# A change to a kernel

A Trainium2 kernel in raw Bass. Each change is traced through the code before it is run; then its result is given, and at the end why.

## The inputs

The reference program's inputs, by name, type and shape:

~~~text
x: float32 [4, 512, 128]
cond_1024: float32 [4, 128]
ctx_1024: float32 [4, 77, 128]
L0_xcond_attn1_wq: float32 [128, 1024]
L0_xcond_attn1_wk: float32 [128, 1024]
L0_xcond_attn1_wv: float32 [128, 1024]
L0_xcond_attn1_wo: float32 [1024, 128]
L0_xcond_attn1_bo: float32 [128]
L0_xcond_attn2_wq: float32 [128, 1024]
L0_xcond_attn2_wk: float32 [128, 1024]
L0_xcond_attn2_wv: float32 [128, 1024]
L0_xcond_attn2_wo: float32 [1024, 128]
L0_xcond_attn2_bo: float32 [128]
L0_xcond_ff_w1: float32 [128, 1024]
L0_xcond_ff_b1: float32 [1024]
L0_xcond_ff_w2: float32 [512, 128]
L0_xcond_ff_b2: float32 [128]
L0_xcond_norm1_w: float32 [128, 256]
L0_xcond_norm1_b: float32 [256]
L0_xcond_norm2_w: float32 [128, 256]
L0_xcond_norm2_b: float32 [256]
L0_xcond_norm3_w: float32 [128, 256]
L0_xcond_norm3_b: float32 [256]
L0_ffn_ln_g: float32 [128]
L0_ffn_ln_b: float32 [128]
L0_ffn_Wq: float32 [128, 1024]
L0_ffn_Wk: float32 [128, 1024]
L0_ffn_Wv: float32 [128, 1024]
L0_ffn_q_scale: float32 [16, 1, 64]
L0_ffn_k_scale: float32 [16, 1, 64]
L0_ffn_Wo: float32 [1024, 128]
L0_ffn_gate_w: float32 [128, 8]
L0_ffn_gate_b: float32 [8]
L0_ffn_w1: float32 [8, 128, 512]
L0_ffn_b1: float32 [8, 512]
L0_ffn_w2: float32 [8, 512, 128]
L0_ffn_b2: float32 [8, 128]
L1_xcond_W: float32 [128, 128]
L1_xcond_kernel: float32 [256, 384]
L1_xcond_recurrent_kernel: float32 [128, 384]
L1_xcond_bias: float32 [384]
L1_ffn_gate_w: float32 [8, 128]
L1_ffn_w1: float32 [8, 128, 512]
L1_ffn_w2: float32 [8, 512, 128]
~~~

## The kernel

This version passes the check below. Parts that the changes do not touch are left out, as marked.

~~~python
import math
from contextlib import ExitStack
import concourse.bass as bass
from concourse import mybir
F32 = mybir.dt.float32
BF16 = mybir.dt.bfloat16
U32 = mybir.dt.uint32
ALU = mybir.AluOpType
ACT = mybir.ActivationFunctionType
AX = mybir.AxisListType
P = 128
B = 4
S = 512
NT = S // P
CTX = 77
CPAD = 96
NP = 8
HD = 64
E = 8
FC = 4
TOPK = 2 * S // E
EPS, EPS_L2 = 1e-5, 1e-12
# ... lines 23 to 29 stand in the diff
LATE = {"masks": 2 * P, "ones_half": P, "cond_t": B, "norm_w": 6 * P, "norm_b": 6, "ctx_t": B * CPAD, "ctx_k": 3 * P,
        "bo1_rows": P, "bo2_rows": P, "ffb2_rows": P, "ln_cols": 2, "g_rows": P, "b_rows": P, "qk_gain": 2 * NP,
        "gate_w": E, "gate_b_rows": E, "gw2": E, "w_t": P, "k_ctx": 3 * P, "r_w": 4 * P, "x_w": 3 * P,
        "bias_rows": 3 * P, "is_key": 3, "numbers": TOPK}
class Counted:
    def __init__(self, sem):
        self.sem, self.base = sem, 0
def layer_norm(nc, ln, name, src, eps_sb, ident, rows_out=None, cols_out=None, scale=None, shift=None,
               add_to=None, gain_rows=None, bias_rows=None, per=NT, at=0, ahead=None):
    n_tiles = B * per
    with ExitStack() as ctx:
        def sb(n, shape):
            return ctx.enter_context(nc.sbuf_tensor(f"{name}_{n}", shape, F32))
        stats, mv = sb("stats", [P, n_tiles, 6]), sb("mv", [P, n_tiles, 2])
        std, rstd = sb("std", [P, n_tiles]), sb("rstd", [P, n_tiles])
        xn = rows_out if gain_rows is None and rows_out is not None else sb("xn", [P, n_tiles, P])
        tp = [ctx.enter_context(nc.psum_tensor(f"{name}_tp{b}", [P, S], F32)) for b in range(B)] if cols_out else None
        block = ctx.enter_context(nc.Block())
        def wait(eng, what, n):
            eng.wait_ge(ln[what].sem, n + ln[what].base)
        if ahead is not None:
            @block.sync
            def _(sp):
                ahead(sp)
        @block.vector
        def _(dve):
# ... lines 56 to 63 left out
            dve.reciprocal(rstd[:], std[:]).then_inc(ln["rstd"].sem, 1)
# ... lines 65 to 78 left out
        def _(act):
            wait(act, "aggr", 1)
            act.activation(std[:], mv[:, :, 1], ACT.Sqrt, bias=eps_sb).then_inc(ln["sqrt"].sem, 1)
            if cols_out is not None:
                for b in range(B):
                    wait(act, "turned", b + 1)
                    act.activation(cols_out(b), tp[b][:, 0:per * P], ACT.Identity, bias=shift(b), scale=scale(b))
# ... lines 86 to 105 left out
def attention(nc, spent, name, h_cols, y, wqkv, wo, weights, ident, out_bias=None, masks=None, norm=None, q_scale=1.0, on_pool=None, then=None):
    causal = masks is not None
    U = 2 * NT
# ... lines 109 to 116 left out
    with ExitStack() as ctx:
        def sb(n, shape, dt=F32):
            return ctx.enter_context(nc.sbuf_tensor(f"{name}_{n}", shape, dt))
        def pb(n):
            return ctx.enter_context(nc.psum_tensor(f"{name}_{n}", [P, S], F32))
        def sem(n):
            return cleared(nc, spent, f"{name}_{n}")
# ... lines 124 to 127 left out
        negmax, total, rtotal = sb("negmax", [P, U]), sb("total", [P, U]), sb("rtotal", [P, U])
        sc = [pb(f"sc{i}") for i in range(4)]
        pt = [pb(f"pt{i}") for i in range(2)]
        ot, vb = pb("ot"), pb("vb")
        s_pq, s_pk, s_pv = sem("pq"), sem("pk"), sem("pv")
        s_qe, s_ke, s_ve = sem("qe"), sem("ke"), sem("ve")
        s_sc, s_max, s_exp, s_rt, s_pn = sem("sc"), sem("max"), sem("exp"), sem("rt"), sem("pn")
# ... lines 135 to 165 left out
        def _(pe):
            def project_qk(it, pair, b):
                wait_positive(pe, s_w, pair * 16 + 16)
                wait_positive(pe, s_exp, it * U - 2)
# ... lines 170 to 177 left out
            def square_sums(it):
                wait_positive(pe, s_exp, it * U)
# ... lines 180 to 192 left out
            def scores(it, n):
                for j in range(2):
# ... lines 195 to 198 left out
                    else:
                        wait_positive(pe, s_exp, it * U + u - 3)
# ... lines 201 to 263 left out
            def turn_rows(b):
                pe.wait_ge(s_nrows, b + 1)
                pe.wait_ge(s_exp, NP * B * U)
# ... lines 267 to 275 left out
        def _(act):
# ... lines 277 to 287 left out
            def norms(it):
                for i in range(2):
                    wait_positive(act, s_ss, it * 2 + i + 1)
                    wait_positive(act, (s_qe, s_ke)[i], it)
                    act.activation(rnorm[:, i, :], sc[2 + i][:], ACT.Ln, bias=eps_l2[i],
# ... lines 293 to 295 left out
            def exponentials(it, u):
                wait_positive(act, s_max, it * U + u + 1)
                act.activation(probs[:, u % 4, 0:keys(u // 2)], sc[u % 4][:, 0:keys(u // 2)], ACT.Exp,
                               bias=negmax[:, u:u + 1], accum_out=total[:, u:u + 1]).then_inc(s_exp, 1)
# ... lines 300 to 342 left out
            for b in range(B):
                act.wait_ge(s_nturn, b + 1)
                act.activation(cols_out(b), sc[b][:], ACT.Identity, bias=shift(b), scale=scale(b))
        @block.vector
        def _(dve):
            def maximum(it, u):
                wait_positive(dve, s_sc, it * U + u + 1)
                dve.tensor_reduce(negmax[:, u:u + 1], sc[u % 4][:, 0:keys(u // 2)], axis=AX.X, op=ALU.max,
                                  negate=True).then_inc(s_max, 1)
            def normalise(it, u):
                wait_positive(dve, s_exp, it * U + u + 1)
                dve.reciprocal(rtotal[:, u:u + 1], total[:, u:u + 1]).then_inc(s_rt, 1)
                wait_positive(dve, s_rt, it * U + u + 1)
                row = probs[:, u % 4, 0:keys(u // 2)]
                dve.tensor_scalar(row, row, rtotal[:, u:u + 1], None, ALU.mult).then_inc(s_pn, 1)
# ... lines 358 to 416 left out
            else:
                dve.tensor_tensor(y[:], y[:], out_bias.rearrange("p (a d) -> p a d", a=1).broadcast_to([P, B * NT, P]),
# ... lines 419 to 427 left out
def first_causal(nc, spent, name, h_cols, y, wqkv, wo, weights, ident, masks, norm, q_scale, kc, vc):
# ... lines 429 to 433 left out
    with ExitStack() as ctx:
        def sb(n, shape, dt=F32):
            return ctx.enter_context(nc.sbuf_tensor(f"{name}_{n}", shape, dt))
        def pb(n):
            return ctx.enter_context(nc.psum_tensor(f"{name}_{n}", [P, S], F32))
        def sem(n):
            return cleared(nc, spent, f"{name}_{n}")
# ... lines 441 to 444 left out
        negmax, total, rtotal = sb("negmax", [P, 2 * B]), sb("total", [P, 2 * B]), sb("rtotal", [P, 2 * B])
        qk, sc = [pb(f"qk{i}") for i in range(2)], [pb(f"sc{j}") for j in range(2)]
        ss, vb, pt, ot = pb("ss"), pb("vb"), pb("pt"), pb("ot")
# ... lines 448 to 451 left out
        s_sc, s_max, s_exp, s_rt, s_pn, s_pt, s_pte = (sem(n) for n in ("sc", "max", "exp", "rt", "pn", "pt", "pte"))
# ... lines 453 to 464 left out
        def _(pe):
# ... lines 466 to 483 left out
            def scores(it, j):
                pe.wait_ge(s_qe, it + 1)
                pe.wait_ge(s_ke, it + 1)
                wait_positive(pe, s_exp, (it - 1) * 2 * B + (j + 1) * B)
# ... lines 488 to 542 left out
        def _(act):
# ... lines 544 to 549 left out
            def norms(it):
                for i in range(2):
                    act.wait_ge(s_ss, it * 2 + i + 1)
                    wait_positive(act, (s_qe, s_ke)[i], it)
                    act.activation(rnorm[:, i, :], ss[:], ACT.Ln, bias=eps_l2[i], scale=(q_scale ** -2, 1.0)[i]).then_inc(s_ln, 1)
                    act.wait_ge(s_ln, it * 2 + i + 1)
                    act.activation(rnorm[:, i, :], rnorm[:, i, :], ACT.Exp, scale=-0.5).then_inc(s_rn, 1)
            def exponentials(it, j):
                act.wait_ge(s_max, it * 2 + j + 1)
                wait_positive(act, s_pt, (it - 1) * 2 + j + 1)
                wait_positive(act, s_rt, (it - 1) * 2 + j + 1)
                for b in range(B):
                    u = j * B + b
                    act.activation(probs[:, j, b, :], sc[j][:, place(b)], ACT.Exp, bias=negmax[:, u:u + 1],
                                   accum_out=total[:, u:u + 1]).then_inc(s_exp, 1)
# ... lines 565 to 573 left out
        def _(pool):
            for it in range(NP):
                for j in range(2):
                    pool.wait_ge(s_rt, it * 2 + j + 1)
                    pool.tensor_tensor(probs[:, j, :, :], probs[:, j, :, :],
                                       rtotal[:, j * B:(j + 1) * B].rearrange("p (b a) -> p b a", a=1).broadcast_to([P, B, P]), ALU.mult)\
                        .then_inc(s_pn, 1)
        @block.vector
        def _(dve):
            def maximum(it, j):
                dve.wait_ge(s_sc, it * 2 + j + 1)
                wait_positive(dve, s_exp, (it - 1) * 2 * B + (j + 1) * B)
                dve.tensor_reduce(negmax[:, j * B:(j + 1) * B], per_batch(sc[j]), axis=AX.X, op=ALU.max, negate=True).then_inc(s_max, 1)
            def reciprocals(it, j):
                dve.wait_ge(s_exp, it * 2 * B + (j + 1) * B)
                wait_positive(dve, s_pn, (it - 1) * 2 + j + 1)
                dve.reciprocal(rtotal[:, j * B:(j + 1) * B], total[:, j * B:(j + 1) * B]).then_inc(s_rt, 1)
# ... lines 591 to 643 left out
def context_attention(nc, spent, name, h_cols, y, keys, outs, s_outs, ident, out_bias, then, ahead, x, x_bias):
    H = 2 * NP
    NTT = B * NT
    HALF = H // 2 * CTX
    CHUNKS = -(-H * CTX // P)
    with ExitStack() as ctx:
        def sb(n, shape):
            return ctx.enter_context(nc.sbuf_tensor(f"{name}_{n}", shape, F32))
        def sem(n):
            return cleared(nc, spent, f"{name}_{n}")
        probs, probs_t = sb("probs", [P, 3, CHUNKS * P]), sb("probs_t", [P, 2, CHUNKS, P])
        top, total, rtotal = sb("top", [P, 2, H // 2]), sb("total", [P, 2, H // 2]), sb("rtotal", [P, 2, H // 2])
        shifted = sb("shifted", [P, 2, HALF])
        sc = [ctx.enter_context(nc.psum_tensor(f"{name}_sc{i}", [P, 2 * BANK], F32)) for i in range(2)]
        pt = [ctx.enter_context(nc.psum_tensor(f"{name}_pt{i}", [P, BANK], F32)) for i in range(3)]
        po = ctx.enter_context(nc.psum_tensor(f"{name}_po", [P, BANK], F32))
        s_sc, s_top, s_shift, s_exp, s_total, s_rt, s_pn, s_pt, s_pte, s_po, s_y, s_y0, s_pad = (
            sem(n) for n in ("sc", "top", "shift", "exp", "total", "rt", "pn", "pt", "pte", "po", "y", "y0", "pad"))
# ... lines 662 to 671 left out
        def scored(u):
            return sc[u % 2][:].rearrange("p (k w) -> p k w", w=BANK)[:, :, 0:4 * CTX].rearrange("p k (h s) -> p k h s", s=CTX)
        def heads(t):
            return t.rearrange("p (h s) -> p h s", s=CTX)
        def banks(t):
            return t.rearrange("p (k h s) -> p k h s", k=2, s=CTX)
        def half_of(u):
            return probs[:, u // 2 % 3, u % 2 * HALF:(u % 2 + 1) * HALF]
        def turned(b):
            return sc[b // 2][:, b % 2 * BANK:(b % 2 + 1) * BANK]
        @block.tensor
        def _(pe):
            def scores(i):
                for half in range(2):
                    u = 2 * i + half
                    wait_positive(pe, s_shift, u - 1)
                    for k in range(2):
                        h = half * H // 2 + k * H // 4
                        last = pe.matmul(sc[u % 2][:, k * BANK:k * BANK + 4 * CTX], h_cols[:, i * P:(i + 1) * P],
# ... lines 691 to 729 left out
        def _(act):
            act.preload_act_table_set("natural_log_exp_and_others")
            for i in range(NTT + 2):
                if i < NTT:
                    for u in (2 * i, 2 * i + 1):
                        act.wait_ge(s_shift, u + 1)
                        wait_positive(act, s_pt, 3 * (i - 3) + 3)
                        act.activation(half_of(u), shifted[:, u % 2, :], ACT.Exp).then_inc(s_exp, 1)
# ... lines 738 to 744 left out
            for b in range(B):
                act.wait_ge(s_nturn, b + 1)
                act.activation(cols_out(b), turned(b), ACT.Identity, bias=shift(b), scale=scale(b))
        @block.gpsimd
        def _(pool):
            pool.memset(probs[:, :, H * CTX:CHUNKS * P], 0.0).then_inc(s_pad, 1)
            pool.tensor_tensor(x[:], x[:], x_bias.rearrange("p (a d) -> p a d", a=1).broadcast_to([P, NTT, P]), ALU.add)
# ... lines 752 to 758 left out
            for u in range(2 * NTT):
                if u in (2 * NT + 8, 4 * NT + 8):
                    deviations(u // (2 * NT) - 2)
                pool.wait_ge(s_rt, u + 1)
                row = heads(half_of(u))
                pool.tensor_tensor(row, row, rtotal[:, u % 2, :].rearrange("p (h a) -> p h a", a=1).broadcast_to([P, H // 2, CTX]),
# ... lines 765 to 768 left out
        def _(dve):
# ... lines 770 to 772 left out
            def shift(u):
                dve.wait_ge(s_top, u + 1)
                wait_positive(dve, s_exp, u - 1)
                by_head = top[:, u % 2, :].rearrange("p (k h a) -> p k h a", k=2, a=1).broadcast_to([P, 2, H // 4, CTX])
                dve.tensor_tensor(banks(shifted[:, u % 2, :]), scored(u), by_head, ALU.subtract).then_inc(s_shift, 1)
            def totals(u):
                dve.wait_ge(s_exp, u + 1)
                dve.tensor_reduce(total[:, u % 2, :], heads(half_of(u)), axis=AX.X, op=ALU.add).then_inc(s_total, 1)
            def reciprocals(u):
                dve.wait_ge(s_total, u + 1)
                wait_positive(dve, s_pn, u - 1)
                dve.reciprocal(rtotal[:, u % 2, :], total[:, u % 2, :]).then_inc(s_rt, 1)
# ... lines 785 to 804 left out
            def add_bias(b):
                out = y[:, b * NT:(b + 1) * NT, :]
                dve.tensor_tensor(out, out, out_bias.rearrange("p (a d) -> p a d", a=1).broadcast_to([P, NT, P]), ALU.add).then_inc(s_y0, 1)
# ... lines 808 to 828 left out
def feed_forward(nc, spent, h_cols, x, y, weights):
    with ExitStack() as ctx:
        def sb(n, shape):
            return ctx.enter_context(nc.sbuf_tensor(f"ff_{n}", shape, F32))
        def pb(n):
            return ctx.enter_context(nc.psum_tensor(f"ff_{n}", [P, S], F32))
        def sem(n):
            return cleared(nc, spent, f"ff_{n}")
        w1_sb, b1_sb, w2_sb, s_w = weights
        gate, hidden = sb("gate", [P, 2, S]), sb("hidden", [P, FC, S])
        up, gt, down = [pb("up0"), pb("up1")], [pb("gt0"), pb("gt1")], pb("down")
# ... lines 840 to 860 left out
        def _(act):
            act.wait_ge(s_w, 48)
            with act.Fori(0, B) as b:
                for f in range(FC):
# ... lines 865 to 867 left out
                    act.activation(gate[:, f % 2, :], gt[f % 2][:], ACT.Gelu, bias=b1_sb[:, FC + f:FC + f + 1])\
# ... lines 869 to 886 left out
def first_experts(nc, spent, name, h_cols, acc, gates, w1, w2, weights):
    w1_sb, w2_sb, b1_sb, s_w, s_b1 = weights
    RING = len(s_w)
    with ExitStack() as ctx:
        def pb(n):
            return ctx.enter_context(nc.psum_tensor(f"{name}_{n}", [P, S], F32))
        def sem(n):
            return cleared(nc, spent, f"{name}_{n}")
        hidden = ctx.enter_context(nc.sbuf_tensor(f"{name}_hidden", [P, 2, FC, S], F32))
        up, down = [pb("up0"), pb("up1")], [pb("down0"), pb("down1")]
# ... lines 897 to 927 left out
        def _(act):
            act.wait_ge(s_b1, 16)
            for n in range(E * FC):
# ... lines 931 to 933 left out
                act.activation(hidden[:, e % 2, f, :], up[n % 2][:], ACT.Gelu_apprx_tanh, bias=b1_sb[:, e, f:f + 1]).then_inc(s_gelu, 1)
# ... lines 935 to 944 left out
def best_experts(nc, name, h_cols, h_rows, x, gw, ident, numbers, known, scratch, w1, w2, out, s_out):
    UNITS, RING = E * B, 8
    with ExitStack() as ctx:
        def sb(n, shape, dt=F32):
            return ctx.enter_context(nc.sbuf_tensor(f"{name}_{n}", shape, dt))
        def pb(n):
            return ctx.enter_context(nc.psum_tensor(f"{name}_{n}", [P, S], F32))
        def sem(n):
            return ctx.enter_context(nc.semaphore(f"{name}_{n}"))
        shifted, expd, probs = (sb(n, [P, B, E]) for n in ("shifted", "expd", "probs"))
        top, total, rtotal = (sb(n, [P, B]) for n in ("top", "total", "rtotal"))
# ... lines 956 to 964 left out
        turned, up, down, sums = ([pb(f"{n}{k}") for k in range(2)] for n in ("turned", "up", "down", "sums"))
        s_w, s_fetch = [sem(f"w{k}") for k in range(2)], [sem(f"fetch{k}") for k in range(RING)]
        s_added = [sem(f"added{k}") for k in range(B // 2)]
        (s_copy, s_fill, s_lg, s_step, s_exp, s_tiles, s_tp, s_best, s_places, s_float, s_lists, s_merge, s_slots, s_turn, s_tokens, s_up, s_gelu,
         s_down, s_result, s_numbers, s_spread, s_sums, s_summed) = (
            sem(n) for n in ("copy", "fill", "lg", "step", "exp", "tiles", "tp", "best", "places", "float", "lists", "merge", "slots", "turn", "tokens",
# ... lines 971 to 1016 left out
        def _(pe):
            def fill_in(n):
                for _ in range(n):
                    pe.matmul(sums[0][:], fill[:, 0:P], fill[:], start=True, stop=True)
# ... lines 1021 to 1044 left out
            for r in range(4, TOPK // 8):
                pe.wait_ge(s_best, r)
                fill_in(2)
# ... lines 1048 to 1051 left out
            fill_in(14)
# ... lines 1053 to 1073 left out
        def _(act):
            act.wait_ge(s_step, 2)
            act.activation(expd[:], shifted[:], ACT.Exp).then_inc(s_exp, 1)
# ... lines 1077 to 1081 left out
        def _(dve):
            def spread_of(x):
                return x[:].rearrange("p (t a) -> p t a", a=1).broadcast_to([P, B, E])
# ... lines 1085 to 1108 left out
            dve.wait_ge(s_exp, 1)
            dve.tensor_reduce(total[:], expd[:], axis=AX.X, op=ALU.add).then_inc(s_step, 1)
            dve.wait_ge(s_step, 3)
            dve.reciprocal(rtotal[:], total[:]).then_inc(s_step, 1)
            dve.wait_ge(s_step, 4)
            dve.tensor_tensor(probs[:], expd[:], spread_of(rtotal), ALU.mult).then_inc(s_tiles, 1)
# ... lines 1115 to 1154 left out
def gating(nc, name, h_cols, gates, gw, gb_rows, ident, acc, b2, per=NT):
    NTT = B * per
    with ExitStack() as ctx:
        def sb(n, shape):
            return ctx.enter_context(nc.sbuf_tensor(f"{name}_{n}", shape, F32))
        def pb(n):
            return ctx.enter_context(nc.psum_tensor(f"{name}_{n}", [P, S], F32))
        def sem(n):
            return ctx.enter_context(nc.semaphore(f"{name}_{n}"))
        logits, shifted = sb("logits", [P, NTT, E]), sb("shifted", [P, NTT, E])
        expd = sb("expd", [P, NTT, E])
        top, total, rtotal = sb("top", [P, NTT]), sb("total", [P, NTT]), sb("rtotal", [P, NTT])
        lg = pb("lg")
        tp = [pb(f"tp{i}") for i in range(4)]
        s_lg, s_step, s_exp, s_g, s_tp, s_ev, s_mm = (sem(n) for n in ("lg", "step", "exp", "g", "tp", "ev", "mm"))
# ... lines 1170 to 1187 left out
        def _(act):
            act.wait_ge(s_step, 3)
            act.activation(expd[:], shifted[:], ACT.Exp).then_inc(s_exp, 1)
        @block.vector
        def _(dve):
# ... lines 1193 to 1200 left out
            if gb_rows is not None:
                bias = gb_rows.rearrange("p (a e) -> p a e", a=1).broadcast_to([P, NTT, E])
                mine(dve.tensor_tensor(logits[:], raw, bias, ALU.add))
# ... lines 1204 to 1206 left out
            def spread(x):
                return x.rearrange("p (t a) -> p t a", a=1).broadcast_to([P, NTT, E])
            mine(dve.tensor_tensor(shifted[:], logits[:], spread(top[:]), ALU.subtract))
            dve.wait_ge(s_exp, 1)
            mine(dve.tensor_reduce(total[:], expd[:], axis=AX.X, op=ALU.add))
            mine(dve.reciprocal(rtotal[:], total[:]))
            dve.tensor_tensor(g3, expd[:], spread(rtotal[:]), ALU.mult).then_inc(s_g, 1)
            dve.wait_ge(s_tp, 1)
            for b in range(B):
                last = dve.tensor_copy(gates_t[:, b * per * P:(b + 1) * per * P], tp[b][0:E, 0:per * P])
            last.then_inc(s_ev, 1)
            dve.wait_ge(s_mm, 1)
            for b in range(B):
                dve.tensor_copy(acc[:, b * NT:b * NT + per, :], tp[b][:, 0:per * P].rearrange("p (t d) -> p t d", d=P))
def recurrence_tables(nc, name, ctx_t, ctx_k, w_t, k_ctx, bias_rows, is_key, score_w, gate_w):
    with ExitStack() as ctx:
        s_mm = ctx.enter_context(nc.semaphore(f"{name}_mm"))
        ps = [ctx.enter_context(nc.psum_tensor(f"{name}_ps{i}", [P, BANK], F32)) for i in range(4)]
        block = ctx.enter_context(nc.Block())
        @block.tensor
        def _(pe):
            pe.matmul(ps[0][:, 0:B * CPAD], w_t, ctx_t, start=True, stop=True).then_inc(s_mm, 1)
            for k in range(3):
                pe.matmul(ps[1 + k][:, 0:3 * P], ctx_k[:, k * P:(k + 1) * P], k_ctx, start=True, stop=True)\
                  .then_inc(s_mm, 1)
        @block.vector
        def _(dve):
            dve.wait_ge(s_mm, 1)
            dve.tensor_copy(score_w, ps[0][:, 0:B * CPAD])
            for k in range(3):
                dve.wait_ge(s_mm, 2 + k)
# ... lines 1238 to 1248 stand in the diff
            return ctx.enter_context(nc.sbuf_tensor(f"gru_{n}", [P, w], dt))
        def pb(n):
            return ctx.enter_context(nc.psum_tensor(f"gru_{n}", [P, BANK], F32))
        def sem(n):
            return ctx.enter_context(nc.semaphore(f"gru_{n}"))
        def tile(n, *shape):
            return ctx.enter_context(nc.sbuf_tensor(f"bg_{n}", [P, *shape], F32))
        def late_sem(n):
            return ctx.enter_context(nc.semaphore(f"bg_{n}"))
        h0, states = sb("h0", B), sb("states", 2 * 3 * B)
        p_t = sb("p_t", 3 * B)
        negmax, rtotal = sb("negmax", 1), sb("rtotal", 1)
        own = sb("own", 4 * 64)
        pre_r, pre_z, th_r, c_in = sb("pre_r", 32), sb("pre_z", 32), sb("th_r", 64), sb("c_in", 64)
# ... lines 1263 to 1275 stand in the diff
        w1, b1, w2, wqkv, wo, kc, vc, masks, qk_gain, gw, gb_rows, b2 = (later[n] for n in (
            "w1", "b1", "w2", "wqkv", "wo", "kc", "vc", "masks", "qk_gain", "gate_w", "gate_b_rows", "b2"))
        bk_in, bk_pair, bk_turn, bk_out = pb("bg_in"), [pb("bg_pair0"), pb("bg_pair1")], pb("bg_turn"), pb("bg_out")
        RING = 3
        w1_sb, w2_sb, b1_sb = tile("w1", RING, FC * P), tile("w2", RING, FC, P), tile("b1", E, FC)
        u, sq, hid = tile("u", 3, S), tile("sq", 2, S), tile("hid", 2, S)
        half_gates = tile("half_gates", B * NT * E)
        s_w = [late_sem(f"w{i}") for i in range(RING)]
        s_b1, s_up, s_bu, s_bsq, s_poly, s_arg, s_bth, s_hid, s_down, s_acc = (
            late_sem(n) for n in ("b1", "up", "u", "sq", "poly", "arg", "th", "hid", "down", "acc"))
        xn = tile("xn", B, P)
        stats, mv, var, rstd, nshift, power = (tile(n, *k) for n, k in (
            ("stats", (B, 6)), ("mv", (B, 2)), ("var", (B,)), ("rstd", (B,)), ("shift", (B,)), ("power", (B,))))
        logits, shifted, expd, gate = (tile(n, B, E) for n in ("logits", "shifted", "expd", "gate"))
        LISTS, UNITS, ROUNDS = NT - 1, E * B, TOPK // 8
        choice_probs, choice_shifted = (sq[:, 0, LISTS * UNITS * i:LISTS * UNITS * (i + 1)].rearrange("p (t e) -> p t e", e=E) for i in range(2))
        choice_top, choice_sum, choice_rsum = (sq[:, 1, LISTS * B * i:LISTS * B * (i + 1)] for i in range(3))
        ranked = [u[0:UNITS, i, 0:LISTS * P] for i in range(2)]
        best, best_up, places_up = (hid[0:UNITS, 0, TOPK * i:TOPK * (i + 1)] for i in range(3))
        places = ctx.enter_context(nc.sbuf_tensor("bg_places", [UNITS, TOPK], U32))
        s_hturn, s_hadd, s_jcols, s_clogits, s_cstep, s_cexp, s_cturn, s_cbest, s_cplaces, s_crev, s_clists, s_ctaken = (
            late_sem(n) for n in ("hturn", "hadd", "jcols", "clogits", "cstep", "cexp", "cturn", "cbest", "cplaces", "crev", "clists", "ctaken"))
        known_gate, known_token = later["known"]
        top, gsum, rgsum = (tile(n, B) for n in ("top", "gsum", "rgsum"))
        gates_t = ctx.enter_context(nc.sbuf_tensor("bg_gates_t", [E, B * P], F32))
# ... lines 1301 to 1316 left out
        C, U = E * FC, NP * B
# ... lines 1318 to 1386 left out
        def _(sp):
# ... lines 1388 to 1397 left out
            sp.dma_start(h0[:], h0_t).then_inc(s_load, 16)
# ... lines 1399 to 1408 left out
        def _(pe):
            def fill_in(n, bank):
                pe.matmul(bank[:, 2 * P:2 * P + n], fill[:, 0:P], fill[:, 0:n], start=True, stop=True)
            def gate_products(bank, lo, hi):
                for k in range(3):
                    for c in range(4):
                        last = pe.matmul(bank[32 * c:32 * c + B, 0:hi - lo], p_t[:, B * k:B * k + B],
                                         gate_w[:, k, GATE_ALL * c + lo:GATE_ALL * c + hi], start=k == 0, stop=k == 2,
                                         tile_position=(0, 32 * c))
                return last
# ... lines 1419 to 1588 left out
                        busy = True
                for at, g in gating_at(t, 5):
                    gate_logits(at, g)
                    busy = True
                for at, g in gating_at(t, 8):
                    turn_gates(at, g)
                    busy = True
                for at, g in gating_at(t, 9):
                    gate_biases(at, g)
                    busy = True
                for g in history_at(t, 0):
                    turn_history(g)
                    busy = True
                for at, do in ((CHOICE, choice_logits), (CHOICE + 7, turn_choice), (TURN, turn_lists)):
                    if t == at:
                        do()
                        busy = True
                return busy
            pe.wait_ge(s_init, n_init)
            for t in range(S):
                busy = t and after_gates(t - 1)
                wait_positive(pe, s_prez, t)
                wait_positive(pe, s_xt, t // P)
                for c in range(4):
                    pe.matmul(ps_own[32 * c:32 * c + B, 0:96], x_t[:, B * t:B * (t + 1)], x_w[:, c, :], start=True, stop=False,
                              tile_position=(0, 32 * c), skip_group_check=True)
# ... lines 1615 to 1621 stand in the diff
                                     start=True, stop=True, tile_position=(0, 32 * b))
                last.then_inc(s_score, 1)
                for k in range(3):
                    for b in range(B):
                        last = pe.matmul(ps_t[32 * b:32 * b + 32, B * k:B * k + B], score_w[:, b, 32 * k:32 * k + 32], state(t),
                                         start=False, stop=True, tile_position=(0, 32 * b), skip_group_check=True)
                last.then_inc(s_turnedmm, 1)
                for c in range(4):
                    last = pe.matmul(ps_own[32 * c:32 * c + B, :], state(t), h_w[:, c, :], start=False, stop=True,
# ... lines 1631 to 1637 stand in the diff
        @block.scalar
        def _(act):
            def unit_input(g, n, m):
                act.wait_ge(s_up, m + 1)
                wait_positive(act, s_hid, m - 2)
                if n == 0:
                    act.wait_ge(s_val, g * U)
                act.activation(u[:, m % 3, :], bk_in[:], ACT.Identity, bias=b1_sb[:, n // FC, n % FC:n % FC + 1]).then_inc(s_bu, 1)
            def square(g, n, m):
                act.wait_ge(s_bu, m + 1)
                wait_positive(act, s_bth, m - 1)
                act.activation(sq[:, m % 2, :], u[:, m % 3, :], ACT.Square).then_inc(s_bsq, 1)
            def tangent(g, n, m):
                act.wait_ge(s_arg, m + 1)
                wait_positive(act, s_hid, m - 1)
                if n < 2:
                    act.wait_ge(s_add, g * U)
                act.activation((bk_turn, bk_out)[m % 2][:], sq[:, m % 2, :], ACT.Tanh).then_inc(s_bth, 1)
            def normalise(at, norm, j):
                act.wait_ge(s_rstd, 4 * at + 4)
                act.activation(normed(norm)[:, j, :], source(norm)[:, j, :], ACT.Identity, bias=nshift[:, j:j + 1],
                               scale=rstd[:, j:j + 1]).then_inc(s_norm, 1)
            def take_rows(at, norm):
                g, which = norm
                act.wait_ge(s_turn, 1 + sum(w != "h" for _, w in NORMS[:at]))
                if which == "g":
                    act.activation(tokens[:, :, g * P:(g + 1) * P], bk_turn[:].rearrange("p (b t) -> p b t", t=P), ACT.Identity,
                                   bias=bias, scale=gain).then_inc(s_cols, 1)
# ... lines 1666 to 1699 left out
            def exponentials(g, n, m, j):
                act.wait_ge(s_amax, 2 * m + j + 1)
                wait_positive(act, s_apt, 2 * (m - 1) + j + 1)
                act.activation(probs[:, j, 0:(g + 1) * P], bk_pair[j][:, 0:(g + 1) * P], ACT.Exp, bias=amax[:, j:j + 1],
# ... lines 1704 to 1763 left out
            act.wait_ge(s_init, n_init)
            act.wait_ge(s_b1, 16)
            act.activation(cand[:], th_r[:, 0:32], ACT.Exp).then_inc(s_table, 1)
            act.wait_ge(s_table, 1)
            for t in range(S):
                act.wait_ge(s_max, t + 1)
                act.wait_ge(s_turnedmm, t + 1)
                act.activation(p_t[:], ps_t, ACT.Exp, bias=negmax[:, 0:1]).then_inc(s_exp, 1)
                after_exp(t)
                act.wait_ge(s_prer, t + 1)
                act.activation(th_r[:, 1:64:2], pre_r[:], ACT.Tanh, scale=0.5).then_inc(s_thr, 1)
                act.wait_ge(s_prez, t + 1)
# ... lines 1776 to 1779 left out
                act.activation(factors[:, 2:3 * B:3], th_z_t[:, 0:B], ACT.Copy, bias=0.5, scale=-0.5).then_inc(s_onez, 1)
                after_candidate(t)
        @block.gpsimd
        def _(pool):
# ... lines 1784 to 1837 left out
            pool.wait_ge(s_init, n_init)
            for t in range(S):
                pool.wait_ge(s_h, t + 1)
                pool.tensor_tensor(terms[:, 0:3 * B].rearrange("p (b k) -> p b k", k=3)[:, :, 1:3],
                                   state(t).rearrange("p (b a) -> p b a", a=1).broadcast_to([P, B, 2]),
# ... lines 1843 to 1849 left out
        def _(dve):
# ... lines 1851 to 1881 left out
            def spread_rows(of):
                return of[:].rearrange("p (t a) -> p t a", a=1).broadcast_to([P, B, E])
            def gate_bias(at, g):
                dve.wait_ge(s_lg, at + 1)
                dve.tensor_tensor(logits[:], bk_pair[1][:, 0:B * E].rearrange("p (t e) -> p t e", e=E),
                                  gb_rows.rearrange("p (a e) -> p a e", a=1).broadcast_to([P, B, E]), ALU.add).then_inc(s_gstep, 1)
# ... lines 1888 to 1896 left out
            def gate_reciprocals(at, g):
                dve.wait_ge(s_gstep, 6 * at + 4)
                dve.reciprocal(rgsum[:], gsum[:]).then_inc(s_gstep, 1)
# ... lines 1900 to 1910 left out
            def scale_rows(g, n, m):
# ... lines 1912 to 1914 left out
                dve.tensor_tensor(rows[:].rearrange("p (h d) -> p h d", d=HD), bk_in[:, 0:2 * P].rearrange("p (h d) -> p h d", d=HD),
                                  rn[:].rearrange("p (h a) -> p h a", a=1).broadcast_to([P, 4, HD]), ALU.mult).then_inc(s_rows, 1)
# ... lines 1917 to 1933 left out
            def spread_choice(of):
                return of.rearrange("p (t a) -> p t a", a=1).broadcast_to([P, LISTS * B, E])
# ... lines 1936 to 1946 left out
            def choice_reciprocals():
                dve.wait_ge(s_cstep, 3)
                dve.reciprocal(choice_rsum, choice_sum).then_inc(s_cstep, 1)
# ... lines 1950 to 2015 left out
                    statistics(at, norm, 3)
                for at, norm in norms_at(t, 1):
                    moments(at, norm, 2)
                    moments(at, norm, 3)
                for first, do in ((6, gate_maximum), (7, gate_sums), (8, gate_product)):
                    for at, g in gating_at(t, first):
                        do(at, g)
                for g in history_at(t, 1):
                    add_states(g)
                for at, do in ((CHOICE + 1, choice_maximum), (CHOICE + 2, choice_shift), (CHOICE + 4, choice_sums), (CHOICE + 5, choice_reciprocals),
                               (CHOICE + 6, choice_product), (CHOICE + 8, take_choice), (TURN + 1, take_lists)):
                    if t == at:
                        do()
                for step, do in enumerate((round_maximum, round_replace, round_index)):
                    for r in round_at(t, step):
                        do(r)
                if REVERSE <= t < REVERSE + 8:
                    reverse_eights(t - REVERSE)
            dve.memset(power[:], -0.5).then_inc(s_init, 1)
            dve.memset(inverse[:], -1.0).then_inc(s_init, 1)
            dve.tensor_scalar(q_gain10[:], qk_gain[:, 0:NP], QK_SCALE, None, ALU.mult).then_inc(s_init, 1)
            dve.memset(th_r[:], 0.0).then_inc(s_init, 1)
            dve.memset(terms[:], 0.0).then_inc(s_init, 1)
            dve.memset(factors[:, 0:3 * B:3], 0.0)
            dve.memset(factors[:, 1:3 * B:3], 1.0).then_inc(s_init, 1)
            dve.memset(signs[:, 0:2 * B:2], -1.0)
# ... lines 2042 to 2050 stand in the diff
            dve.tensor_scalar(halved, halved, 0.5, None, ALU.mult).then_inc(s_init, 1)
            dve.wait_ge(s_init, n_init)
            dve.wait_ge(s_load, 16)
            dve.tensor_copy(state(0), h0[:]).then_inc(s_h, 1)
            for t in range(S):
                before_maximum(t)
                dve.wait_ge(s_score, t + 1)
                dve.tensor_reduce(negmax[:], ps_s[:, 0:CTX], axis=AX.X, op=ALU.max, negate=True).then_inc(s_max, 1)
# ... lines 2059 to 2066 stand in the diff
                                         op0=ALU.mult, op1=ALU.add).then_inc(s_prer, 1)
                dve.wait_ge(s_cmm, t + 1)
                dve.scalar_tensor_tensor(out=own[:, 193:256:2], in0=ps_c, scalar=rtotal[:, 0:1], in1=own[:, 64:128:2],
                                         op0=ALU.mult, op1=ALU.add).then_inc(s_u, 1)
                dve.wait_ge(s_zmm, t + 1)
                dve.scalar_tensor_tensor(out=pre_z[:], in0=ps_z, scalar=rtotal[:, 0:1], in1=own[:, 128:192:2],
                                         op0=ALU.mult, op1=ALU.add).then_inc(s_prez, 1)
                dve.wait_ge(s_thr, t + 1)
                dve.wait_ge(s_u, t + 1)
                dve.tensor_tensor_scan(c_in[:], th_r[:], own[:, 192:256], 0.0, ALU.mult, ALU.add).then_inc(s_cin, 1)
                dve.wait_ge(s_thz, t + 1)
                dve.wait_ge(s_olds, t + 1)
                if t:
                    dve.wait_ge(s_hist, t)
                dve.transpose(th_z_t[:], th_z[:]).then_inc(s_tz, 1)
                dve.wait_ge(s_cand, t + 1)
                dve.transpose(terms[:, 0:96:3], cand[:]).then_inc(s_tc, 1)
                dve.wait_ge(s_tc, t + 1)
                dve.wait_ge(s_onez, t + 1)
                at = (t + 1) % 2 * 3 * B
                dve.tensor_tensor_scan(states[:, at:at + 3 * B], factors[:], terms[:, 0:3 * B], 0.0, ALU.mult, ALU.add)\
                   .then_inc(s_h, 1)
def add_history(nc, x, history, ident):
    with ExitStack() as ctx:
        s_tp = ctx.enter_context(nc.semaphore("hist_tp"))
        tp = ctx.enter_context(nc.psum_tensor("hist_tp", [P, S], F32))
# ... lines 2093 to 2104 left out
def norm_twice(nc, spent, name, x, eps_twice, ident, cols_out, gain, bias, ahead):
    n_tiles = B * NT
    with ExitStack() as ctx:
        def sb(n, shape):
            return ctx.enter_context(nc.sbuf_tensor(f"{name}_{n}", shape, F32))
        def sem(n):
            return cleared(nc, spent, f"{name}_{n}")
        stats, mv = sb("stats", [P, n_tiles, 6]), sb("mv", [P, n_tiles, 2])
        std, rstd, xn = sb("std", [P, n_tiles]), sb("rstd", [P, n_tiles]), sb("xn", [P, n_tiles, P])
        tp = [ctx.enter_context(nc.psum_tensor(f"{name}_tp{b}", [P, S], F32)) for b in range(B)]
# ... lines 2115 to 2120 left out
        def _(dve):
# ... lines 2122 to 2129 left out
            dve.reciprocal(rstd[:], std[:]).then_inc(s_rstd, 1)
# ... lines 2131 to 2143 left out
        def _(act):
            act.wait_ge(s_aggr, 1)
            act.activation(std[:], mv[:, :, 1], ACT.Sqrt, bias=eps_twice, scale=1.0 + EPS).then_inc(s_sqrt, 1)
            for b in range(B):
                act.wait_ge(s_turned, b + 1)
                act.activation(cols_out(b), tp[b][:], ACT.Identity, bias=bias(b), scale=gain(b))
def front(nc, spent, x, y, cols_out, eps, ident, s_late, n_late, narrow, columns, tables, ahead):
# ... lines 2151 to 2153 left out
    with ExitStack() as ctx:
        def sb(n, shape):
            return ctx.enter_context(nc.sbuf_tensor(f"front_{n}", shape, F32))
        def pb(n):
            return ctx.enter_context(nc.psum_tensor(f"front_{n}", [P, BANK], F32))
        def sem(n):
            return cleared(nc, spent, f"front_{n}")
        stats, mv = sb("stats", [P, n_tiles, 6]), sb("mv", [P, n_tiles, 2])
        std, rstd, xn = sb("std", [P, 2, n_tiles]), sb("rstd", [P, 2, n_tiles]), sb("xn", [P, n_tiles, P])
        k_sb, v_sb = sb("k_sb", [P, 2, B, CTX]), sb("v_sb", [P, 2, B, CTX])
        pk, pv, tp = pb("pk"), pb("pv"), [pb("tp0"), pb("tp1")]
        pa, po = [pb("pa0"), pb("pa1")], [pb("po0"), pb("po1")]
# ... lines 2166 to 2169 left out
        context = ctx_cols.rearrange("p (b s) -> p b s", s=CPAD)[:, :, 0:CTX]
        n_out = B * CTX
        def by_key(bank):
            return bank[:, 0:n_out].rearrange("p (b s) -> p b s", s=CTX)
        @block.sync
        def _(sp):
            ahead(sp)
            for h in range(H):
                sp.wait_ge(s_ot, h + 1)
                sp.dma_start(scratch[:, h * CTX:(h + 1) * CTX, :].rearrange("b k n -> k b n"), raw[:, :, h, :]).then_inc(s_raw, 16)
        @block.tensor
        def _(pe):
# ... lines 2182 to 2201 left out
            for pair in range(NP):
# ... lines 2203 to 2214 left out
                for b in range(B):
                    for j in range(2):
                        last = pe.matmul(po[j][0:CTX, b * P:(b + 1) * P], v_sb[HD * j:HD * j + HD, slot, b, :],
# ... lines 2218 to 2224 left out
        def _(act):
            def take_columns(b):
                act.wait_ge(s_turned, b + 1)
                act.wait_ge(s_columns, 1)
                act.activation(cols_out(b), tp[b % 2][:], ACT.Identity, bias=columns_of[:, B + b:B + b + 1],
                               scale=columns_of[:, b:b + 1]).then_inc(s_cols, 1)
            act.wait_ge(s_aggr, 1)
            act.activation(std[:, 0, :], mv[:, :, 1], ACT.Sqrt, bias=eps[0]).then_inc(s_sqrt, 1)
            act.activation(std[:, 1, :], mv[:, :, 1], ACT.Sqrt, bias=eps[1], scale=1.0 + EPS).then_inc(s_sqrt, 1)
            for pair in range(NP):
# ... lines 2235 to 2241 left out
                for j in range(2):
                    act.activation(raw[:, :, 2 * pair + j, :], po[j][0:CTX, :].rearrange("p (b n) -> p b n", n=P), ACT.Copy).then_inc(s_ot, 1)
# ... lines 2244 to 2246 left out
        def _(pool):
            pool.memset(outs[:, :, H * CTX // P, :], 0.0)
# ... lines 2249 to 2252 left out
        def _(dve):
# ... lines 2254 to 2261 left out
            dve.reciprocal(rstd[:], std[:]).then_inc(s_rstd, 1)
# ... lines 2263 to 2282 left out
def program(nc, a, out):
    with ExitStack() as ctx:
# ... lines 2285 to 2307 left out
        cross_keys = cross.enter_context(nc.sbuf_tensor("cross_keys", [P, B, 2 * NP, CTX], F32))
        cross_outs = cross.enter_context(nc.sbuf_tensor("cross_outs", [P, B, -(-2 * NP * CTX // P), P], F32))
        s_outs = cleared(nc, spent, "cross_outs_in")
        scratch = nc.dram_tensor("cross_scratch", (B, 2 * NP * CTX, P), F32).ap()
# ... lines 2312 to 2314 left out
        raw = tabled.enter_context(nc.sbuf_tensor("ctab_raw", [CTX, B, 2 * NP, P], F32))
# ... lines 2316 to 2330 left out
        g_rows = c["g_rows"].rearrange("p (a d) -> p a d", a=1).broadcast_to([P, B * NT, P])
        b_rows = c["b_rows"].rearrange("p (a d) -> p a d", a=1).broadcast_to([P, B * NT, P])
# ... lines 2333 to 2337 left out
        gain, bias = (lambda b: c["ln_cols"][:, 0:1]), (lambda b: c["ln_cols"][:, 1:2])
# ... lines 2339 to 2344 left out
        def load_first(weights, wqkv, wo):
            def load(sp):
                sp.dma_start(weights[0][:], wqkv[0]).then_inc(weights[2], 16)
                sp.dma_start(weights[1][:], wo[0]).then_inc(weights[3], 16)
            return load
# ... lines 2350 to 2356 left out
        def read_outs(pool):
            whole = 2 * NP * CTX // P
            pool.wait_ge(s_raw, 16 * 2 * NP)
            for b in range(B):
                pool.dma_start(cross_outs[:, b, 0:whole, :], scratch[b, 0:whole * P, :].rearrange("(c p) n -> p c n", p=P)).then_inc(s_outs, 16)
                pool.dma_start(cross_outs[0:2 * NP * CTX - whole * P, b, whole, :], scratch[b, whole * P:2 * NP * CTX, :]).then_inc(s_outs, 16)
# ... lines 2363 to 2383 left out
        with ExitStack() as own:
            kc = own.enter_context(nc.sbuf_tensor("keys", [P, NP, B, 3 * P], F32))
            vc = own.enter_context(nc.sbuf_tensor("values", [P, NP, B, 3, P], F32))
            first = own.enter_context(ExitStack())
            weights = pair_weights("causal")
            norm_twice(nc, spent, "ln_ef", x, c["eps"][:, 5:6], ident, by_batch, gain, bias, load_first(weights, a["wqkv3"], a["wo3"]))
# ... lines 2390 to 2393 left out
            moe = own.enter_context(ExitStack())
# ... lines 2395 to 2403 left out
            layer_norm(nc, ln, "ln_g", y, eps, ident, scale=gain, shift=bias, per=HEAD, cols_out=lambda b: h_cols[:, b * S:b * S + HEAD * P],
# ... lines 2405 to 2412 left out
            x_t = own.enter_context(nc.sbuf_tensor("x_t", [P, S * B], F32))
            score_w = own.enter_context(nc.sbuf_tensor("score_w", [P, B, CPAD], F32))
            gate_w = own.enter_context(nc.sbuf_tensor("ctx_gate_w", [P, 3, 4 * GATE_ALL], F32))
# ... lines 2416 to 2420 left out
            recurrence_tables(nc, "tables", c["ctx_t"], c["ctx_k"], c["w_t"], c["k_ctx"],
                              c["bias_rows"], c["is_key"], score_w[:].rearrange("p b s -> p (b s)"), gate_w)
            later = {"h_cols": h_cols[:], "x": x, "y": y, "g_rows": g_rows[:, 0:B, :],
                     "b_rows": b_rows[:, 0:B, :], "gain": c["ln_cols"][:, 0:1], "bias": c["ln_cols"][:, 1:2], "ident": ident,
# ... lines 2425 to 2433 left out
def laid_out(np, i):
# ... lines 2435 to 2444 left out
    for n, w in ((1, "attn1"), (2, "attn2")):
        a[f"bo{n}_rows"] = np.broadcast_to(f[f"{x0}{w}_bo"], (P, P))
# ... lines 2447 to 2455 left out
    a["ffb2_rows"] = np.broadcast_to(f[x0 + "ff_b2"], (P, P))
    a["ln_cols"] = np.stack([f["L0_ffn_ln_g"], f["L0_ffn_ln_b"]], 1)
    a["g_rows"] = np.broadcast_to(f["L0_ffn_ln_g"], (P, P))
    a["b_rows"] = np.broadcast_to(f["L0_ffn_ln_b"], (P, P))
    a["qk_gain"] = np.concatenate([f[f"L0_ffn_{n}_scale"].reshape(NP, P).T for n in "qk"], 1)
    a["gate_w"], a["gate_b_rows"] = f["L0_ffn_gate_w"], np.broadcast_to(f["L0_ffn_gate_b"], (P, E))
# ... lines 2462 to 2464 left out
    ctx_t[:, :, :CTX] = f["ctx_1024"].transpose(2, 0, 1)
# ... lines 2466 to 2471 left out
    a["bias_rows"] = np.broadcast_to(chunks(f["L1_xcond_bias"], [1, 2, 0]).reshape(3 * P), (P, 3 * P))
# ... lines 2473 to 2475 left out
    a["eps"] = np.broadcast_to(np.array([EPS, EPS_L2, 1.0, 0.0, EPS_L2 / QK_SCALE ** 2, EPS ** 2], np.float32), (P, 6))
# ... lines 2477 to 2480 left out
    a["mask_l"] = np.stack([group == b for b in range(B)] + [64 + row >= CTX]).astype(np.float32)
    a["mask_r"] = np.where(np.stack([batch != b for b in range(B)] + [chunk == 2]), -1e30, 0.0).astype(np.float32)
    a["is_key"] = (32 * np.arange(3)[None, :] + row[:, None] < CTX).astype(np.float32)
    a["numbers"] = np.broadcast_to(np.arange(1, TOPK + 1).astype(np.float32), (P, TOPK))
# ... lines 2485 to 2501 left out
~~~

## The check

Each version is built for the chip and then run in the instruction-level simulator with its race detector on. The run must end, and the outputs must be finite and agree with the reference within bounds. A version can fail by a data race, a semaphore race, a deadlock, NaN or inf, wrong values, a read of memory that it has not written, or a refusal by the build. The simulator fills memory that was never written with NaN and refuses most reads of bytes that still belong to an earlier tile. The race detector takes semaphore waits and drains, with what follows from them, as order. Queue order serves between TensorE's matmuls and transposes, except in the row-tile case below; on another engine it does not order a compute instruction's write after an earlier compute instruction's read, whatever the distance. It also counts as data races, when nothing orders them, two engines on one PSUM bank and 32-partition quadrant, reads included; two matmuls from different row tiles of one tiling mode into one bank and quadrant; and two Pool instructions in which different Q7 cores both read or both write the same 16 partitions, the cores being counted from each operand's start partition. A wait on an engine's compute instruction covers its earlier compute instructions. Most reads of SBUF or PSUM bytes last written under another tensor's name are refused, padding included.

## Change 1, to the kernel above

~~~diff
--- before.py
+++ after.py
@@ -23,7 +23,7 @@
 QK_SCALE = 10.0
 BANK = 512
 HEAD = 1
-GATE_C, GATE_Z, GATE_ALL = 34, 66, 98
+GATE_R, GATE_C, GATE_Z, GATE_ALL = 2, 34, 66, 98
 GELU_LINEAR = (2 / math.pi) ** 0.5
 GELU_CUBE = 0.044715 * GELU_LINEAR
 EARLY = {"ident": P, "eps": 6}
@@ -1238,11 +1238,11 @@
                 by_chunk = gate_w[:, k, :].rearrange("p (c g) -> p c g", c=4)
                 bias = bias_rows.rearrange("p (c g) -> p c g", c=4)
                 product = ps[1 + k][:, 0:3 * P].rearrange("p (c g) -> p c g", c=4)
-                dve.scalar_tensor_tensor(out=by_chunk[:, :, 0:32], in0=bias[:, :, 0:32], scalar=is_key[:, k:k + 1],
+                dve.scalar_tensor_tensor(out=by_chunk[:, :, GATE_R:GATE_C], in0=bias[:, :, 0:32], scalar=is_key[:, k:k + 1],
                                          in1=product[:, :, 0:32], op0=ALU.mult, op1=ALU.add)
                 dve.scalar_tensor_tensor(out=by_chunk[:, :, GATE_C:GATE_ALL], in0=bias[:, :, 32:96], scalar=is_key[:, k:k + 1],
                                          in1=product[:, :, 32:96], op0=ALU.mult, op1=ALU.add)
-                dve.tensor_copy(by_chunk[:, :, 32:GATE_C], is_key[:, k:k + 1].rearrange("p (a b) -> p a b", a=1).broadcast_to([P, 4, 2]))
+                dve.tensor_copy(by_chunk[:, :, 0:GATE_R], is_key[:, k:k + 1].rearrange("p (a b) -> p a b", a=1).broadcast_to([P, 4, 2]))
 def recurrence(nc, x_t, score_w, gate_w, h_w, x_w, mask_l, mask_r, h0_t, later):
     with ExitStack() as ctx:
         def sb(n, w, dt=F32):
@@ -1263,13 +1263,13 @@
         th_z, th_z_t, cand, factors, terms = sb("th_z", 32), sb("th_z_t", 32), sb("cand", 32), sb("factors", 3 * B), sb("terms", 96)
         signs = sb("signs", 2 * B)
         fill = sb("fill", 2 * P, BF16)
-        ps_sr, ps_tc, ps_oz = pb("ps_sr"), pb("ps_tc"), pb("ps_oz")
-        ps_s, ps_r, ps_total = ps_sr[:, 0:CTX + 1], ps_sr[:, P:P + GATE_C], ps_sr[:, P + 32:P + 33]
-        ps_t, ps_c = ps_tc[:, 0:3 * B], ps_tc[:, P:P + 32]
+        ps_sc, ps_tr, ps_oz = pb("ps_sc"), pb("ps_tr"), pb("ps_oz")
+        ps_s, ps_c, ps_totals = ps_sc[:, 0:CTX + 1], ps_sc[:, P:P + 32], ps_sc[:, 192:192 + GATE_R]
+        ps_t, ps_r = ps_tr[:, 0:3 * B], ps_tr[:, P:P + 32]
         ps_own, ps_z = ps_oz[:, 0:P], ps_oz[:, P:P + 32]
-        (s_init, s_load, s_table, s_score, s_turnedmm, s_ownmm, s_rmm, s_cmm, s_zmm, s_max, s_exp, s_rt, s_own, s_prer, s_thr, s_prez,
+        (s_init, s_load, s_table, s_score, s_turnedmm, s_ownmm, s_total, s_rmm, s_cmm, s_zmm, s_max, s_exp, s_rt, s_own, s_prer, s_thr, s_prez,
          s_thz, s_u, s_cin, s_cand, s_tz, s_onez, s_tc, s_h, s_olds, s_hist) = (
-            sem(n) for n in ("init", "load", "table", "score", "turnedmm", "ownmm", "rmm", "cmm", "zmm", "max", "exp", "rt", "own",
+            sem(n) for n in ("init", "load", "table", "score", "turnedmm", "ownmm", "total", "rmm", "cmm", "zmm", "max", "exp", "rt", "own",
                              "prer", "thr", "prez", "thz", "u", "cin", "cand", "tz", "onez", "tc", "h", "olds", "hist"))
         h_cols, x, y, g_rows, b_rows, gain, bias, ident = (later[n] for n in (
             "h_cols", "x", "y", "g_rows", "b_rows", "gain", "bias", "ident"))
@@ -1615,7 +1615,7 @@
                 pe.matmul(ps_t, mask_l, mask_r, start=True, stop=False, skip_group_check=True)
                 if not busy:
                     for i in range(3):
-                        fill_in(2 * P, ps_sr)
+                        fill_in(2 * P, ps_sc)
                 pe.wait_ge(s_h, t + 1)
                 for b in range(B):
                     last = pe.matmul(ps_s[32 * b:32 * b + 32, :], state(t)[:, b:b + 1].broadcast_to([P, 32]), score_w[:, b, 0:CTX + 1],
@@ -1631,7 +1631,9 @@
                                      tile_position=(0, 32 * c), skip_group_check=True)
                 last.then_inc(s_ownmm, 1)
                 pe.wait_ge(s_exp, t + 1)
-                gate_products(ps_r, 0, GATE_C).then_inc(s_rmm, 1)
+                gate_products(ps_totals, 0, GATE_R).then_inc(s_total, 1)
+                gate_products(ps_r, GATE_R, GATE_C).then_inc(s_rmm, 1)
+                pe.wait_ge(s_rt, t + 1)
                 gate_products(ps_c, GATE_C, GATE_Z).then_inc(s_cmm, 1)
                 pe.wait_ge(s_own, t + 1)
                 gate_products(ps_z, GATE_Z, GATE_ALL).then_inc(s_zmm, 1)
@@ -2042,9 +2044,8 @@
             dve.memset(signs[:, 1:2 * B:2], 1.0).then_inc(s_init, 1)
             dve.memset(fill[:], 1.0).then_inc(s_init, 1)
             dve.memset(ps_oz[:], 0.0).then_inc(s_init, 1)
-            dve.memset(ps_tc[:], 0.0).then_inc(s_init, 1)
-            dve.memset(ps_sr[:, 0:P + 32], 0.0)
-            dve.memset(ps_sr[:, P + 32:BANK], 1.0).then_inc(s_init, 1)
+            dve.memset(ps_tr[:], 0.0).then_inc(s_init, 1)
+            dve.memset(ps_sc[:], 1.0).then_inc(s_init, 1)
             dve.memset(own[:], 0.0).then_inc(s_init, 1)
             halved = h_w[:, :, 32:64]
             dve.tensor_scalar(h_w[:, :, 96:P], h_w[:, :, 96:P], 0.5, None, ALU.mult).then_inc(s_init, 1)
@@ -2059,8 +2060,9 @@
                 after_maximum(t)
                 dve.wait_ge(s_ownmm, t + 1)
                 dve.tensor_copy(own[:, 0:256:2], ps_own).then_inc(s_own, 1)
+                dve.wait_ge(s_total, t + 1)
+                dve.reciprocal(rtotal[:], ps_totals[:, 0:1]).then_inc(s_rt, 1)
                 dve.wait_ge(s_rmm, t + 1)
-                dve.reciprocal(rtotal[:], ps_total).then_inc(s_rt, 1)
                 dve.wait_ge(s_rt, t + 1)
                 dve.wait_ge(s_own, t + 1)
                 dve.scalar_tensor_tensor(out=pre_r[:], in0=ps_r[:, 0:32], scalar=rtotal[:, 0:1], in1=own[:, 0:64:2],
~~~

### Trace

1. Hunks in the diff's order.
   - Constants: adds `GATE_R = 2`; `GATE_C`, `GATE_Z`, `GATE_ALL` stay 34, 66, 98.
   - `recurrence_tables`: within each 98-column chunk of `gate_w`, the r columns move from 0:32 to 2:34 and the two `is_key` columns from 32:34 to 0:2.
   - PSUM: `ps_sr`, `ps_tc` become `ps_sc` (scores 0:78, c 128:160, totals 192:194) and `ps_tr` (`ps_t` 0:12, r 128:160). `ps_oz` stays. One semaphore, `s_total`, is added.
   - The PE filler targets `ps_sc`.
   - PE: the totals product comes first and increments `s_total`, then r, then a new `pe.wait_ge(s_rt, t + 1)`, then c.
   - Memsets: `ps_tr` to 0, `ps_sc` to 1.
   - DVE: the reciprocal moves to after `s_total`, ahead of the `s_rmm` wait.

2. Table columns. `by_chunk[:, :, GATE_R:GATE_C]` is 34 - 2 = 32 wide, matching `bias[:, :, 0:32]` and `product[:, :, 0:32]`. `GATE_C:GATE_ALL` is 64 wide against 32:96. The copy into 0:2 has shape [P, 4, 2], matching its broadcast source. The three ranges 0:2, 2:34 and 34:98 are disjoint and fill all 98 columns, so every chunk column is written under the `gate_w` name. On the reading side, `GATE_ALL * c + lo` for c = 3 gives 294:296 (totals), 296:328 (r), 328:360 (c), 360:392 (z); 392 = 4 * 98 is the end. Each slice meets its own columns, and the widths 2, 32, 32, 32 agree with `ps_totals`, `ps_r`, `ps_c`, `ps_z`.

3. Semaphore list. The tuple reads ownmm, total, rmm, and so does the string list; both have one more entry in the same place, so all later names stay aligned. `s_total` rises by one per t from PE only, and DVE waits for t + 1. `s_rt` rises only by the DVE reciprocal, and the new PE wait asks for t + 1. No other increment can meet either wait. The total of live semaphores cannot be formed from the printed lines; the growth is one.

4. Init count. Before, `ps_tc` gave one increment and the two `ps_sr` memsets gave one. Now `ps_tr` gives one and `ps_sc` one. The sum that `n_init` expects is unchanged, and PE waits for it before any matmul in these banks.

5. Could the new wait close a cycle? At t = 0 PE issues scores, turned and own products, waits for `s_exp` 1, then issues totals (`s_total` 1) and r (`s_rmm` 1), and stops at `s_rt` 1. DVE at t = 0 has issued the max, `after_maximum(0)` and the own copy on `s_ownmm` 1; it then waits for `s_total` 1, already issued on PE, and does the reciprocal. The reciprocal waits for nothing PE does after its stop. `after_maximum` is left out, but PE already had to wait within the same step for `s_own`, which follows `after_maximum`; the new wait adds only the reciprocal after that point. The same holds at t = 255 and t = 511. No cycle.

6. Bank `ps_sc`, quadrant by quadrant. Is the score read by DVE still running when totals are written? The max increments `s_max`, ACT waits for it before the exponential, and PE waits for `s_exp` t + 1 before totals: ordered. Does the totals read meet the c products? PE waits for `s_rt` t + 1, which the reciprocal raises on completion, before c: ordered. Does the c read meet the next step's fillers or scores? DVE reads `ps_c`, then issues z with `s_prez`; PE's `wait_positive(pe, s_prez, t)` at step t asks for step t - 1's z, which covers the earlier c read, and the printed filler and scores come after it. While DVE reads c, PE is writing z in `ps_oz`.

7. Bank `ps_tr`. ACT reads `ps_t` before raising `s_exp`; PE writes r only after that wait. DVE reads r after `s_rmm` t + 1, while PE writes c to `ps_sc` and z to `ps_oz`. The next write to `ps_tr` is the mask product, behind `s_prez`, which covers the r read. So the collision that the Trainium skill's PSUM page describes for any two engines on one bank and quadrant has no pair here. `ps_oz` keeps its order: own read, `s_own`, then z.

8. Accumulation bits. The PSUM page states that a first matmul clears bits over the whole 2 KiB bank in the quadrants written. Is any group open when one starts? Totals run k = 0, 1, 2 for all four quadrants and finish before anything else starts in `ps_sc`; c starts after them, and data at 192:194 stays. In `ps_tr`, the mask product starts `ps_t`, the turned products finish it, and r starts only after `s_exp`. No group in either bank is cut. The filler range 256:512 misses 192:194 and 128:160.

9. Rows that the gate products never write. Each writes 4 partitions per quadrant, yet DVE reads all 128. The reciprocal in other rows sees `ps_sc` at 1.0, and nothing printed writes columns 192:194 there (scores stop at 78, filler starts at 256), so `rtotal` is 1. `ps_r` in those rows is 0, as before. `ps_c` there changes from 0 to 1: does that spread? The odd columns of `own` become 1 + 0, the scan over `th_r` stays finite, and the candidate transpose within 32-blocks sends rows 4 to 31 to `terms` columns 12 and up, whereas the final scan reads `terms[:, 0:3 * B]`, columns 0 to 11. It neither reaches a state nor makes NaN.

10. DVE hazards. `rtotal` is rewritten at t after three reads at t - 1. `s_total` t + 1 comes from a PE matmul behind PE's wait on `s_prez` t, whose increment follows all three reads: ordered. The r product's read of `rtotal` follows `wait_ge(s_rt, t + 1)`. `p_t` is rewritten by ACT only after scores of t + 1, behind z on PE's queue.

11. Operands. The reciprocal reads a [128, 1] fp32 PSUM column; the r product has one tensor in PSUM (`ps_r`) and one in SBUF. Both are legal for VectorE. The totals output has two fp32 columns inside one bank. Whether left-out lines still use `ps_sr` or `ps_tc` cannot be seen; every printed use is renamed.

12. Weighing. No fault has appeared on the printed lines. The riskiest new access is the c product written into the bank from which DVE reads the totals; `pe.wait_ge(s_rt, t + 1)` closes it, and the `s_prez` wait closes the next trip. The forecast is a pass, the remaining doubt being the unseen helper lines.

Verdict before the run: it passes the check (chance of passing: 90 in 100).

### Result

The version passed the check. It also gave the right result on a Trainium2 chip.

## Why change 1 passed

A near version failed with a data race:

~~~text
PsumBankConflict: PSUM bank conflict (core 0): DVE READ(gru_ps_tc) and the earlier PE WRITE(gru_ps_tc) both use PSUM bank 1, partitions 0-31, and nothing orders them: the earlier instruction is PE instruction #3879 and engine DVE is only synchronized with PE instructions through #3862.
Prior Instruction I-10899 :  PE Matmult out=[dt.float32@gru_ps_tc_set+128:[[512, 4], [1, 32]]] in=[dt.float32@ctx_gate_w_set+426:[[1176, 128], [1, 32]], dt.float32@gru_p_t_set+4:[[12, 128], [1, 4]]] start_tensor_calc=False stop_tensor_calc=False tile_size=(128, 32) tile_position=(0, 0) 
[cut]
~~~

From that version to this one:

~~~diff
--- before.py
+++ after.py
@@ -1264,7 +1264,7 @@
         signs = sb("signs", 2 * B)
         fill = sb("fill", 2 * P, BF16)
-        ps_sr, ps_tc, ps_oz = pb("ps_sr"), pb("ps_tc"), pb("ps_oz")
-        ps_s, ps_r, ps_totals = ps_sr[:, 0:CTX + 1], ps_sr[:, P:P + 32], ps_tc[:, 192:192 + GATE_R]
-        ps_t, ps_c = ps_tc[:, 0:3 * B], ps_tc[:, P:P + 32]
+        ps_sc, ps_tr, ps_oz = pb("ps_sc"), pb("ps_tr"), pb("ps_oz")
+        ps_s, ps_c, ps_totals = ps_sc[:, 0:CTX + 1], ps_sc[:, P:P + 32], ps_sc[:, 192:192 + GATE_R]
+        ps_t, ps_r = ps_tr[:, 0:3 * B], ps_tr[:, P:P + 32]
         ps_own, ps_z = ps_oz[:, 0:P], ps_oz[:, P:P + 32]
         (s_init, s_load, s_table, s_score, s_turnedmm, s_ownmm, s_total, s_rmm, s_cmm, s_zmm, s_max, s_exp, s_rt, s_own, s_prer, s_thr, s_prez,
@@ -1616,5 +1616,5 @@
                 if not busy:
                     for i in range(3):
-                        fill_in(2 * P, ps_sr)
+                        fill_in(2 * P, ps_sc)
                 pe.wait_ge(s_h, t + 1)
                 for b in range(B):
@@ -1634,4 +1634,5 @@
                 gate_products(ps_totals, 0, GATE_R).then_inc(s_total, 1)
                 gate_products(ps_r, GATE_R, GATE_C).then_inc(s_rmm, 1)
+                pe.wait_ge(s_rt, t + 1)
                 gate_products(ps_c, GATE_C, GATE_Z).then_inc(s_cmm, 1)
                 pe.wait_ge(s_own, t + 1)
@@ -2044,6 +2045,6 @@
             dve.memset(fill[:], 1.0).then_inc(s_init, 1)
             dve.memset(ps_oz[:], 0.0).then_inc(s_init, 1)
-            dve.memset(ps_tc[:], 1.0).then_inc(s_init, 1)
-            dve.memset(ps_sr[:], 0.0).then_inc(s_init, 1)
+            dve.memset(ps_tr[:], 0.0).then_inc(s_init, 1)
+            dve.memset(ps_sc[:], 1.0).then_inc(s_init, 1)
             dve.memset(own[:], 0.0).then_inc(s_init, 1)
             halved = h_w[:, :, 32:64]
~~~

The riskiest place is the short DVE read of the totals, `dve.reciprocal(rtotal[:], ps_totals[:, 0:1])`, because PE carries on with more gate products after `s_total`. Two lines keep it apart from PE. The layout puts r in `ps_tr`, so the r product may run during that read. `pe.wait_ge(s_rt, t + 1)` then holds the c product, which shares `ps_sc` with the totals, until the reciprocal has completed.

The near version had `ps_totals` and `ps_c` both in `ps_tc`, and no such wait. In the message, the PE write is to `gru_ps_tc` at +128, with `ctx_gate_w` at +426 and `p_t` at +4. Since 426 = 392 + 34, this is the c product at k = 1, c = 0, its fifth matmul. DVE is synchronized only through #3862; if the gate matmuls are numbered in succession, 3862 + 12 r products + 5 gives #3879, so #3862 is the last totals matmul. The DVE reader is therefore very likely the reciprocal. The message does not name that instruction.

The deciding rule, in the message and on the skill's PSUM page, is that two engines may not use one bank and quadrant unordered, even at different columns.

The trace in hindsight. Step 6 decided it: it asked whether the totals read meets the c products and closed that with the `s_rt` wait, the exact pair the near version's message points to. Step 7 then placed r in the other bank. Steps 5, 11 and 12 leaned on left-out lines: `after_maximum`, any remaining use of the old bank names, and the unseen helpers. The pass settles those doubts for the build and the simulator, and the chip run separately gave the right result. The finite spill of 1.0 into unused rows, worked out in step 9, is consistent with both results.

To carry over. When an early read of a PSUM result is split off so that PE can run ahead, list each matmul PE issues before that read completes, and check that each writes another bank or quadrant or is behind a wait that covers the read (on the reader's semaphore, or on an increment that follows the read). Disjoint columns of one bank do not suffice.
